# A change to a kernel

A Trainium2 kernel in raw Bass. Each change is traced through the code before it is run; then its result is given, and at the end why.

## The inputs

From the reference program:

~~~python
kernel_name = 'mk_xattn_ffn_d2_seqx_r4_0efcf5'
~~~

The reference program's inputs, by name, type and shape:

~~~text
x: float32 [4, 1024, 256]
ctx_512: float32 [4, 77, 128]
L0_xattn_Wq: float32 [256, 256]
L0_xattn_bq: float32 [256]
L0_xattn_Wk: float32 [128, 256]
L0_xattn_bk: float32 [256]
L0_xattn_Wv: float32 [128, 256]
L0_xattn_bv: float32 [256]
L0_xattn_Wo: float32 [256, 256]
L0_xattn_bo: float32 [256]
L0_ffn_wg: float32 [256, 8]
L0_ffn_w1: float32 [8, 256, 512]
L0_ffn_w3: float32 [8, 256, 512]
L0_ffn_w2: float32 [8, 512, 256]
L1_xattn_Wq: float32 [256, 256]
L1_xattn_Wkv: float32 [512, 128]
L1_xattn_Wo: float32 [256, 256]
L1_ffn_router_W: float32 [256, 15]
L1_ffn_router_b: float32 [15]
L1_ffn_sW1: float32 [256, 256]
L1_ffn_sb1: float32 [256]
L1_ffn_sW2: float32 [256, 256]
L1_ffn_sb2: float32 [256]
L1_ffn_eW1: float32 [15, 256, 256]
L1_ffn_eb1: float32 [15, 256]
L1_ffn_eW2: float32 [15, 256, 256]
L1_ffn_eb2: float32 [15, 256]
~~~

## The kernel

This version passes the check below. Parts that the changes do not touch are left out, as marked.

~~~python
from contextlib import ExitStack
import concourse.bass as bass
from concourse import mybir
ALU = mybir.AluOpType
ACT = mybir.ActivationFunctionType
F32 = mybir.dt.float32
F32R = mybir.dt.float32r
I32 = mybir.dt.int32
BF16 = mybir.dt.bfloat16
AX_X = mybir.AxisListType.X
P = 128
BATCH, SEQ, D = 4, 1024, 256
TOK = BATCH * SEQ
NT = TOK // P
GT = 4
GN = GT * P
NG = TOK // GN
DC = D // P
KV, CTX = 77, 128
H, DH = 16, 16
HC = H // DC
VC = [(0, 6), (6, 11), (11, 16)]
SUMS = 96
EPS = 1e-5
E0, CAP, HID0 = 8, 1024, 512
E1, TOP, HID1 = 15, 3, 256
BLK = 256
NBLK = (TOP * TOK + E1 * (BLK - 1)) // BLK
BANK = 512
class Sem:
    def __init__(self, handle):
        self.handle, self.value = handle, 0
    def now(self):
        return self, self.value
    def mark(self, by):
        self.value += by
        return (self, self.value)
class Lane:
    def __init__(self):
        self.steps, self.seen = [], {}
    def wait(self, *marks):
        for m in marks:
            if m is not None and self.seen.get(m[0], 0) < m[1]:
                self.seen[m[0]] = m[1]
                self.steps.append(lambda eng, m=m: eng.wait_ge(m[0].handle, m[1]))
    def do(self, call, sem=None, by=1):
        if sem is None:
            self.steps.append(call)
            return None
        self.steps.append(lambda eng: call(eng).then_inc(sem.handle, by))
        return sem.mark(by)
    def play(self, eng):
        for s in self.steps:
            s(eng)
class Banks:
    def __init__(self, tensors):
        self.tensors, self.free, self.n = tensors, [None] * len(tensors), 0
    def take(self):
        i = self.n % len(self.tensors)
        self.n += 1
        return i, self.tensors[i], self.free[i]
    def release(self, i, mark):
        self.free[i] = mark
def interleave(*streams):
    live = [[g, n] for g, n in streams]
    while live:
        for item in list(live):
            for _ in range(item[1]):
                try:
                    next(item[0])
                except StopIteration:
                    live.remove(item)
                    break
def f(ap):
    return ap.bitcast(F32)
def build(nc, A, out):
    pe, act, dve, pool, sp = (Lane() for _ in range(5))
    ctx = ExitStack()
    names = {}
    def sem(name):
        if name not in names:
            names[name] = Sem(ctx.enter_context(nc.semaphore("s_" + name)))
        return names[name]
    def sb(stack, name, shape, dt=F32):
        return stack.enter_context(nc.sbuf_tensor(name, shape, dt))
    with ctx:
        bank = [ctx.enter_context(nc.psum_tensor(f"bank{i}", [P, BANK], F32)) for i in range(8)]
        x_sb = sb(ctx, "x_sb", [P, NT, D])
        ident = sb(ctx, "ident", [P, P])
        neg_half = sb(ctx, "neg_half", [P, GT])
        phase_end = sem("phase_end")
        plane_d = nc.dram_tensor("plane_scratch", (TOP * TOK, D), F32, kind="Internal").ap()
        xn_d = nc.dram_tensor("xn_scratch", (TOK, D), F32, kind="Internal").ap()
        acc_d = nc.dram_tensor("acc_scratch", (TOK, D), F32, kind="Internal").ap()
        s_const = sem("const")
        zero = pool.do(lambda e: e.memset(ident[:, :], 0.0), s_const)
        pool.wait(zero)
        pool.do(lambda e: e.affine_select(out=ident[:, :], in_=ident[:, :], compare_op=ALU.not_equal, fill=1.0,
                                          base=0, pattern=[[-1, P]], channel_multiplier=1), s_const)
        const_done = pool.do(lambda e: e.memset(neg_half[:, :], -0.5), s_const)
        x_in = A["x"].rearrange("b (t p) d -> p (b t) d", p=P)
        def load_x(g):
            return [sp.do(lambda e: e.dma_start(x_sb[:, g * GT:(g + 1) * GT, :], x_in[:, g * GT:(g + 1) * GT, :]),
                          sem(f"x_io{g}"), 16)]
        def rows(d):
            return d.rearrange("(t p) d -> p t d", p=P)
        def end_phase():
            for lane in (pe, act, dve, pool, sp):
                lane.do(lambda e: e.drain(), phase_end)
            for lane in (pe, act, dve, pool, sp):
                lane.wait((phase_end, phase_end.value))
        def split_weights(stack, name, source, shape, stage, arrived):
            hi, lo = sb(stack, name + "_hi", shape, F32R), sb(stack, name + "_lo", shape, F32R)
            pool.wait(arrived)
            m = pool.do(lambda e: e.tensor_copy(hi[:], stage), sem("weights"))
            pool.wait(m)
            m = pool.do(lambda e: e.tensor_tensor(lo[:], stage, f(hi[:]), ALU.subtract), sem("weights"))
            return hi, lo, m
        def matmul3(o, w_hi, w_lo, x_hi, x_lo, first, last, done=None):
            pe.do(lambda e: e.matmul(o, w_hi, x_hi, start=first, stop=False))
            pe.do(lambda e: e.matmul(o, w_lo, x_hi, start=False, stop=False))
            return pe.do(lambda e: e.matmul(o, w_hi, x_lo, start=False, stop=last), done)
        def layernorm_steps(g, tmp, xn, ready, free):
            b = g % 2
            stats, mv, rstd = tmp
            dve.wait(*ready)
            for j in range(GT):
                m = dve.do(lambda e, j=j: e.bn_stats(stats[:, b, j, :], x_sb[:, g * GT + j, :]), sem("ln_stats"))
                if j % 2:
                    yield
            dve.wait(m)
            for j in range(GT):
                m = dve.do(lambda e, j=j: e.bn_aggr(mv[:, b, j, :], stats[:, b, j, :]), sem("ln_stats"))
            dve.wait(m)
            m = dve.do(lambda e: e.tensor_scalar(rstd[:, b, 0, :], mv[:, b, :, 1], EPS, None, ALU.add), sem("ln_var"))
            pool.wait(m, const_done)
            rstd_done = pool.do(lambda e: e.tensor_tensor(rstd[:, b, 1, :], rstd[:, b, 0, :], neg_half[:, :], ALU.pow),
                                sem("ln_rstd"))
            yield
            dve.wait(rstd_done, *free)
            for j in range(GT):
                m = dve.do(lambda e, j=j: e.tensor_scalar(xn[:, j, :], x_sb[:, g * GT + j, :], mv[:, b, j, 0:1],
                                                          rstd[:, b, 1, j:j + 1], ALU.subtract, ALU.mult),
                           sem("ln_out"))
                if j % 2:
                    yield
            return m
        def layernorm(*args):
            steps = layernorm_steps(*args)
            while True:
                try:
                    next(steps)
                except StopIteration as end:
                    return end.value
        def transpose_split(banks, src, src_ready, hi, lo, free, what):
            marks = []
            for c in range(DC):
                i, w, bank_free = banks.take()
                pe.wait(bank_free, src_ready, const_done)
                for j in range(GT):
                    m = pe.do(lambda e, w=w, c=c, j=j: e.transpose(w[:, j * P:(j + 1) * P],
                                                                   src[:, j, c * P:(c + 1) * P], ident[:, :]),
                              sem(what + "_T") if j == GT - 1 else None)
                act.wait(m, *free)
                m = act.do(lambda e, w=w, c=c: e.activation(hi[:, c, :], w[:, :], ACT.Copy), sem(what + "_hi"))
                dve.wait(m, *free)
                m = dve.do(lambda e, w=w, c=c: e.tensor_tensor(lo[:, c, :], w[:, :], f(hi[:, c, :]), ALU.subtract),
                           sem(what + "_lo"))
                banks.release(i, m)
                marks.append(m)
                yield
            return marks[-1]
        def attention(L, wq_d, wk_d, wv_d, wo_d, bq_d, bk_d, bv_d, bo_d, load_x):
            xr = [load_x(0)]
            st = ExitStack()
            with st:
# ... lines 177 to 186 left out
                NV = len(VC)
# ... lines 188 to 190 left out
                o_sb = sb(st, n + "o", [P, NV, GN])
                stage = o_sb[:].rearrange("p c n -> p (c n)")[:, 0:(DC + NV) * D].rearrange("p (k n) -> p k n", n=D)
                wk = sb(st, n + "wk", [P, D])
                wv = sb(st, n + "wv", [P, D])
# ... lines 195 to 203 left out
                def load(dst, src, name):
                    return sp.do(lambda e: e.dma_start(dst, src), sem("attn_in_" + name), 16)
                ctx_in = load(ctx_sb[:], A["ctx_512"].rearrange("b s c -> s b c"), "ctx")
                wk_in = load(wk[:], wk_d, "wk")
                wv_in = load(wv[:], wv_d, "wv")
                wq_in = load(stage[:, 0:DC, :], wq_d.rearrange("(c p) n -> p c n", p=P), "wq")
                m = pool.do(lambda e: e.memset(stage[:, DC:, :], 0.0), sem("attn_mask"))
                sp.wait(m)
                for c, (h0, h1) in enumerate(VC):
                    wo_in = load(stage[0:(h1 - h0) * DH, DC + c, :], wo_d[h0 * DH:h1 * DH, :], "wo")
                if bq_d is not None:
                    bq_in = load(qb[:, 0:DC], bq_d, "bq")
                    bk_in = load(qb[:, DC:2 * DC], bk_d, "bk")
                    bo_in = load(bob[:], bo_d.rearrange("(a n) -> a n", a=1).broadcast_to([P, D]), "bo")
                    bv_in = load(bvb[:], bv_d.rearrange("(a n) -> a n", a=1).broadcast_to([KV, D]), "bv")
                else:
                    bq_in = bk_in = dve.do(lambda e: e.memset(qb[:], 0.0), sem("attn_bias"))
                    bv_in = dve.do(lambda e: e.memset(bvb[:], 0.0), sem("attn_bias"))
# ... lines 222 to 225 left out
                pool.wait(m)
                m = pool.do(lambda e: e.affine_select(out=head[:], in_=head[:], compare_op=ALU.is_ge, fill=0.0,
                                                      base=0, pattern=[[-DH, HC]], channel_multiplier=1),
                            sem("attn_mask"))
                pool.wait(m)
                m = pool.do(lambda e: e.affine_select(out=head[:], in_=head[:], compare_op=ALU.is_ge, fill=0.0,
                                                      base=DH - 1, pattern=[[DH, HC]], channel_multiplier=-1),
                            sem("attn_mask"))
                head_done = m
                pool.do(lambda e: e.memset(ones16[:], 1.0), sem("attn_mask"))
                for c, (h0, h1) in enumerate(VC):
                    for base, sign in ((h0 * DH, 1), (DH - 1 - h0 * DH, -1)):
                        pool.wait(sem("attn_mask").now())
                        m = pool.do(lambda e, c=c, base=base, sign=sign: e.affine_select(
                            out=ones16[:, c, :], in_=ones16[:, c, :], compare_op=ALU.is_ge, fill=0.0, base=base,
                            pattern=[[sign, SUMS]], channel_multiplier=-sign * DH), sem("attn_mask"))
                ones16_done = m
# ... lines 243 to 294 left out
                NR = 6
                prob = sb(st, n + "prob", [KV, NR, GN])
                TS = P // H
# ... lines 298 to 301 left out
                M = {("xn", 0): ln0}
                def mark(what, g):
                    return M.get((what, g))
                def norm(g):
                    M["xn", g] = yield from layernorm_steps(g, ln_tmp, xn, xr[g], [mark("xT", g - 1)])
# ... lines 307 to 387 left out
                def pad(b):
                    pool.wait(v_done, mark("pv_p", ((b - 1) * SEQ // GN) * H - 1))
                    for h0, h1 in VC:
                        for h in range(h0, h1):
                            M["vpad", b] = pool.do(lambda e, h=h, col=(h - h0) * DH: e.tensor_copy(
                                vpad[b % 2][:, h, col:col + DH], v_sb[:, b, h * DH:(h + 1) * DH]), sem("attn_pad"))
                def values(g, h):
                    b = g * GN // SEQ
                    k = g * H + h
                    c = [h0 <= h < h1 for h0, h1 in VC].index(True)
                    h0, h1 = VC[c]
                    if h == h0:
                        pv_bank[g, c] = pv.take()
                    i, w, bf = pv_bank[g, c]
                    pe.wait(bf, M["prob", k], M["vpad", b])
                    M["pv_p", k] = pe.do(lambda e: e.matmul(w[:, :], vpad[b % 2][:, h, :], prob[:, k % NR, :],
                                                            start=(h == h0), stop=(h == h1 - 1)), sem("attn_pv_p"))
                def unload(g, c):
                    i, w, _ = pv_bank[g, c]
                    h0, h1 = VC[c]
                    rows = SUMS + h1 - h0
                    act.wait(M["pv_p", g * H + h1 - 1], mark("oT", (g - 1) * NV + c), wo_done)
                    m = act.do(lambda e: e.activation(o_sb[0:rows, c, :], w[0:rows, :], ACT.Copy), sem("attn_o"))
                    pv.release(i, m)
                    M["o", g, c] = m
                    sp.wait(m, mark("recip", g - 1))
                    M["sums", g] = sp.do(lambda e: e.dma_start(
                        sums[h0 * TS:h1 * TS, :], o_sb[SUMS:rows, c, :].rearrange("h (a t) -> h a t", a=TS)),
                        sem("attn_sums"), 16)
                def reciprocals(g):
                    dve.wait(M["sums", g])
                    m = M["recip", g] = dve.do(lambda e: e.reciprocal(recip[:], sums[:]), sem("attn_recip"))
                    dve.wait(m, mark("rh", g - 1))
                    m = dve.do(lambda e: e.tensor_copy(recip_hi[:], recip[:]), sem("attn_recip"))
                    dve.wait(m)
                    m = dve.do(lambda e: e.tensor_tensor(recip_lo[:], recip[:], f(recip_hi[:]), ALU.subtract),
                               sem("attn_recip"))
                    sp.wait(m, mark("rb_p", g - 1))
                    for dst, src in ((rh_hi, recip_hi), (rh_lo, recip_lo)):
                        M["rh", g] = sp.do(lambda e, dst=dst, src=src: e.dma_start(
                            f(dst[:]).rearrange("h (a t) -> h a t", a=TS), f(src[:])), sem("attn_rh"), 16)
# ... lines 429 to 476 left out
                LAG = 2
# ... lines 478 to 533 left out
                OVER, OVER_END = 6, 8
                full = []
                for g in range(NG + 1):
                    over_at = OVER_END if g == NG - 1 else OVER
                    queries, tops = (query(g + 1), maxima(g + 1)) if g + 1 < NG else (none, none)
                    second = norm(g + 2) if g + 2 < NG else none
                    over, rest = (normalise(g - 1), back(g - 1)) if g > 0 else (none, none)
                    for h in range(H):
                        if g < NG:
# ... lines 543 to 567 left out
                end_phase()
            return [[M["x", g]] for g in range(NG)]
        def experts_swiglu(xr):
            st = ExitStack()
            with st:
# ... lines 573 to 576 left out
                with ExitStack() as s2:
# ... lines 578 to 592 left out
                    def norm(g):
                        ts = slice(g * GT, (g + 1) * GT)
                        sp.wait(*xr[g])
                        acc_in.append(sp.do(lambda e: e.dma_start(rows(acc_d)[:, ts, :], x_sb[:, ts, :]),
                                            sem(f"x_io{g}"), 16))
                        normed[g] = yield from layernorm_steps(g, ln_tmp, xn[:, ts, :], xr[g], [])
                        sp.wait(normed[g])
                        xn_outs.append(sp.do(lambda e: e.dma_start(rows(xn_d)[:, ts, :], xn[:, ts, :]),
                                             sem("xn_out"), 16))
                    def turned(g):
                        for c in range(DC):
                            i, w, bf = work.take()
                            pe.wait(bf, normed[g])
                            for j in range(GT):
                                m = pe.do(lambda e, w=w, c=c, j=j: e.transpose(
                                    w[:, j * P:(j + 1) * P], xn[:, g * GT + j, c * P:(c + 1) * P], ident[:, :]),
                                    sem(n + "xT_p") if j == GT - 1 else None)
                            act.wait(m, xT_used[g % 2])
                            m = act.do(lambda e, w=w, c=c: e.activation(xT[g % 2][:, c, :], w[:, :], ACT.Copy),
# ... lines 612 to 614 left out
                    def products(g):
                        pe.wait(xT_done[g], wg_in)
                        for j in range(GT):
                            t = g * GT + j
                            for c in range(DC):
                                m = pe.do(lambda e, c=c, j=j, t=t: e.matmul(
                                    logits[:, t * E0:(t + 1) * E0], xT[g % 2][:, c, j * P:(j + 1) * P], wg[:, c, :],
                                    start=(c == 0), stop=(c == DC - 1)), sem(n + "logits"))
                        xT_used[g % 2] = m
                        return m
                    xT_done = {}
                    ahead = norm(0)
                    for _ in range(3):
                        next(ahead)
                    for g in range(NG):
                        now, ahead = ahead, norm(g + 1) if g + 1 < NG else iter(())
                        for _ in range(3):
                            next(ahead, None)
                        for _ in now:
                            pass
                        turned(g)
                        if g > 0:
                            products(g - 1)
                    m = products(NG - 1)
                    xn_out = xn_outs[-1]
                    def bc(k):
                        return red[:, k, :].rearrange("p (t o) -> p t o", o=1).broadcast_to([P, NT, E0])
                    lgv = logits[:, 0:NT * E0].rearrange("p (t e) -> p t e", e=E0)
                    dve.wait(m)
                    m = dve.do(lambda e: e.tensor_reduce(red[:, 0, :], lgv, AX_X, ALU.max), s_gate)
                    dve.wait(m)
                    m = dve.do(lambda e: e.tensor_tensor(lg[:], lgv, bc(0), ALU.subtract), s_gate)
                    act.wait(m)
                    m = act.do(lambda e: e.activation(lg[:], lg[:], ACT.Exp), sem(n + "exp"))
                    dve.wait(m)
                    m = dve.do(lambda e: e.tensor_reduce(red[:, 1, :], lg[:], AX_X, ALU.add), s_gate)
                    dve.wait(m)
                    m = dve.do(lambda e: e.reciprocal(red[:, 2, :], red[:, 1, :]), s_gate)
                    dve.wait(m)
                    m = dve.do(lambda e: e.tensor_tensor(pr[:], lg[:], bc(2), ALU.mult), s_gate)
                    select_tokens(s2, n, pr, score, slot, m)
                    end_phase()
                ffn_blocks(st, n, score, slot, xn_out, acc_in)
                end_phase()
        NCH = P // E0
        CHT = NT // NCH
        CHN = CHT * P
        def select_tokens(s2, n, pr, score, slot, ready):
            s = sem(n + "sel")
            cb = Banks([bank[3], bank[4]])
            prc = sb(s2, n + "prc", [P, CHT, E0, NCH])
            prT = sb(s2, n + "prT", [P, CHN])
            junk = sb(s2, n + "junk", [P, CHN])
            cnt = sb(s2, n + "cnt", [P, 2])
            cand = sb(s2, n + "cand", [P, 2], I32)
            flip = sb(s2, n + "flip", [P, 1], I32)
            bits = sb(s2, n + "bits", [P, 31], I32)
            same = sb(s2, n + "same", [P, E0, NCH])
            before = sb(s2, n + "before", [P, E0, NCH])
            eq = sb(s2, n + "eq", [P, CHN])
            gt = sb(s2, n + "gt", [P, CHN])
            rank = sb(s2, n + "rank", [P, CHN])
            zeros = sb(s2, n + "zeros", [P, CHN])
            tot = sb(s2, n + "tot", [P, 4])
            k = sem(n + "selc")
            m = pool.do(lambda e: e.memset(same[:], 1.0), k)
            m = pool.do(lambda e: e.memset(zeros[:], 0.0), k)
            pool.wait(m)
            for sgn, base in ((1, 0), (-1, NCH - 1)):
                m = pool.do(lambda e, sgn=sgn, base=base: e.affine_select(
                    out=same[:], in_=same[:], compare_op=ALU.is_ge, fill=0.0, base=base,
                    pattern=[[-sgn * NCH, E0], [0, NCH]], channel_multiplier=sgn), k)
                pool.wait(m)
            m = pool.do(lambda e: e.affine_select(out=before[:], in_=same[:], compare_op=ALU.is_gt, fill=0.0, base=0,
                                                  pattern=[[NCH, E0], [1, NCH]], channel_multiplier=-1), k)
            for b in range(30):
                m = pool.do(lambda e, b=b: e.memset(bits[:, b:b + 1], 1 << b), k)
            consts = m
            same2, before2 = same[:].rearrange("p e c -> p (e c)"), before[:].rearrange("p e c -> p (e c)")
            dve.wait(ready)
            m = dve.do(lambda e: e.tensor_copy(prc[:].rearrange("p j e c -> p e c j"),
                                               pr[:].rearrange("p (c j) e -> p e c j", j=CHT)), s)
            pe.wait(m)
            i, w, bf = cb.take()
            for j in range(CHT):
                m = pe.do(lambda e, w=w, j=j: e.transpose(w[:, j * P:(j + 1) * P],
                                                          prc[:, j, :, :].rearrange("p e c -> p (e c)"), ident[:, :]),
                          sem(n + "selp"))
            dve.wait(m, consts)
            m = dve.do(lambda e, w=w: e.tensor_copy(prT[:], w[:, 0:CHN]), s)
            cb.release(i, m)
            dve.wait(m)
            m = dve.do(lambda e: e.tensor_copy(cand[:, 0:1], bits[:, 29:30]), s)
            for b in range(29, -1, -1):
                dve.wait(m)
                m = dve.do(lambda e: e.tensor_scalar(junk[:], prT[:], cand[:, 0:1].bitcast(F32), None, ALU.is_ge,
                                                     ALU.add, accum_out=cnt[:, 0:1]), s)
                i, w, bf = cb.take()
                pe.wait(m, bf)
                m = pe.do(lambda e, w=w: e.matmul(w[:, 0:1], same2, cnt[:, 0:1], start=True, stop=True),
                          sem(n + "selp"))
                dve.wait(m)
                m = dve.do(lambda e, w=w, b=b: e.tensor_scalar(flip[:], w[:, 0:1], float(CAP), float(1 << b),
                                                               ALU.is_lt, ALU.mult), s)
                cb.release(i, m)
                dve.wait(m)
                if b:
                    m = dve.do(lambda e, b=b: e.scalar_tensor_tensor(
                        out=cand[:, 0:1], in0=flip[:], scalar=bits[:, b - 1:b], in1=cand[:, 0:1],
                        op0=ALU.bitwise_or, op1=ALU.bitwise_xor), s)
                else:
                    m = dve.do(lambda e: e.tensor_tensor(cand[:, 0:1], flip[:], cand[:, 0:1], ALU.bitwise_xor), s)
            thr = cand[:, 0:1].bitcast(F32)
            dve.wait(m)
            dve.do(lambda e: e.tensor_scalar(gt[:], prT[:], thr, None, ALU.is_gt, ALU.add, accum_out=tot[:, 0:1]), s)
            m = dve.do(lambda e: e.tensor_scalar(eq[:], prT[:], thr, None, ALU.is_equal, ALU.add,
                                                 accum_out=tot[:, 1:2]), s)
            i, w, bf = cb.take()
            pe.wait(m, bf)
            pe.do(lambda e, w=w: e.matmul(w[:, 0:1], same2, tot[:, 0:1], start=True, stop=True))
            m1 = pe.do(lambda e, w=w: e.matmul(w[:, 1:2], before2, tot[:, 1:2], start=True, stop=True),
                       sem(n + "selp"))
            dve.wait(m)
            m = dve.do(lambda e: e.tensor_tensor_scan(rank[:], eq[:], zeros[:], 0.0, ALU.add, ALU.add), s)
            dve.wait(m1)
            m2 = dve.do(lambda e, w=w: e.tensor_copy(tot[:, 2:4], w[:, 0:2]), s)
            cb.release(i, m2)
            dve.wait(m2)
            m = dve.do(lambda e: e.tensor_tensor(tot[:, 0:1], tot[:, 2:3], tot[:, 3:4], ALU.add), s)
            dve.wait(m)
            m = dve.do(lambda e: e.tensor_scalar(rank[:], rank[:], tot[:, 0:1], float(CAP), ALU.add, ALU.is_le), s)
            dve.wait(m)
            m = dve.do(lambda e: e.tensor_tensor(eq[:], eq[:], rank[:], ALU.mult), s)
            dve.wait(m)
            m = dve.do(lambda e: e.tensor_tensor(gt[:], gt[:], eq[:], ALU.add), s)
            dve.wait(m)
            m = dve.do(lambda e: e.tensor_tensor_scan(rank[:], gt[:], zeros[:], 0.0, ALU.add, ALU.add), s)
            pe.wait(m)
            i, w, bf = cb.take()
            pe.wait(bf)
            m1 = pe.do(lambda e, w=w: e.matmul(w[:, 0:1], before2, rank[:, CHN - 1:CHN], start=True, stop=True),
                       sem(n + "selp"))
            m = dve.do(lambda e: e.tensor_tensor(prT[:], prT[:], gt[:], ALU.mult), s)
            dve.wait(m1)
            m2 = dve.do(lambda e, w=w: e.tensor_copy(tot[:, 0:1], w[:, 0:1]), s)
            cb.release(i, m2)
            dve.wait(m2)
            m2 = dve.do(lambda e: e.scalar_tensor_tensor(out=rank[:], in0=rank[:], scalar=tot[:, 0:1], in1=gt[:],
                                                         op0=ALU.add, op1=ALU.mult), s)
            for src, dst, off, done in ((prT, score, 0.0, m), (rank, slot, -1.0, m2)):
                i, w, bf = cb.take()
                pe.wait(bf, done)
                for j in range(CHT):
                    m = pe.do(lambda e, w=w, j=j, src=src: e.transpose(w[:, j * P:(j + 1) * P],
                                                                       src[:, j * P:(j + 1) * P], ident[:, :]),
                              sem(n + "selp"))
                dve.wait(m)
                m = dve.do(lambda e, w=w, dst=dst, off=off: e.tensor_scalar(
                    dst[:].rearrange("p (c j) e -> p j e c", j=CHT),
                    w[:, 0:CHN].rearrange("p (j e c) -> p j e c", j=CHT, e=E0), off, None, ALU.add), s)
                cb.release(i, m)
        def ffn_blocks(st, n, score, slot, xn_out, acc_in):
            tb, ab, yb, lb = Banks(bank[0:2]), Banks(bank[2:5]), Banks(bank[5:7]), Banks(bank[7:8])
            HCH = HID0 // P
            ST = CAP // P
            NBE = ST // GT
            NB = E0 * NBE
            LT = 8
# ... lines 783 to 791 left out
            cols = (DC * HID0, DC * HID0, HCH * D)
            stage = sb(st, n + "stage", [P, sum(cols)])
            wts = [(sb(st, n + f"w_hi{i}", [P, sum(cols)], F32R), sb(st, n + f"w_lo{i}", [P, sum(cols)], F32R))
                   for i in range(2)]
            iota_row = sb(st, n + "iota_row", [P, P])
            tok_id = sb(st, n + "tok_id", [P, NT])
            slot_i = sb(st, n + "slot_i", [P, NT, E0], I32)
            slot_col = sb(st, n + "slot_col", [P, NT, E0], I32)
            slot_row = sb(st, n + "slot_row", [P, NT, E0], I32)
            in_col = sb(st, n + "in_col", [P, NT, ST])
            score_hi = sb(st, n + "score_hi", [P, NT], F32R)
            score_lo = sb(st, n + "score_lo", [P, NT])
            payload = sb(st, n + "payload", [P, NT, 3, ST], F32R)
            in_row = [sb(st, n + f"in_row{i}", [P, LT, P], F32R) for i in range(2)]
            ids = sb(st, n + "ids", [P, E0, ST], I32)
            weight = sb(st, n + "weight", [P, E0, ST])
            M = {}
            def mark(*k):
                return M.get(k)
            s_iota = sem(n + "iota")
            pool.do(lambda q: q.iota(iota_row[:], [[1, P]], base=0, channel_multiplier=0,
                                     allow_small_or_imprecise_dtypes=True), s_iota)
            iota_done = pool.do(lambda q: q.iota(tok_id[:], [[P, NT]], base=0, channel_multiplier=1,
                                                 allow_small_or_imprecise_dtypes=True), s_iota)
            s_list = sem(n + "list")
            m = dve.do(lambda q: q.tensor_copy(slot_i[:], slot[:]), s_list)
# ... lines 818 to 821 left out
            def over_cols(a):
                return a.rearrange("p (t o) -> p t o", o=1).broadcast_to([P, NT, ST])
            def lists(e):
                dve.wait(slots_done, iota_done, mark("list_p", e - 1))
                m = dve.do(lambda q: q.tensor_tensor(
                    in_col[:], over_cols(slot_col[:, :, e]),
                    iota_row[:, 0:ST].rearrange("p (o a) -> p o a", o=1).broadcast_to([P, NT, ST]), ALU.is_equal),
                    s_list)
                m = dve.do(lambda q: q.tensor_copy(score_hi[:], score[:, :, e]), s_list)
                dve.wait(m)
                m = dve.do(lambda q: q.tensor_tensor(score_lo[:], score[:, :, e], f(score_hi[:]), ALU.subtract),
                           s_list)
                dve.wait(m)
                for k, v in enumerate((tok_id[:], f(score_hi[:]), score_lo[:])):
                    m = dve.do(lambda q, k=k, v=v: q.tensor_tensor(payload[:, :, k, :], in_col[:], over_cols(v),
                                                                   ALU.mult), s_list)
                yield
                il, w, bf = lb.take()
                def rows_of(s0):
                    b = s0 // LT % 2
                    dve.wait(mark("in_row_p", b))
                    return dve.do(lambda q: q.tensor_tensor(
                        in_row[b][:], slot_row[:, s0:s0 + LT, e].rearrange("p (t o) -> p t o", o=1)
                        .broadcast_to([P, LT, P]),
                        iota_row[:].rearrange("p (o r) -> p o r", o=1).broadcast_to([P, LT, P]), ALU.is_equal),
                        s_list)
                ahead = rows_of(0)
                yield
                for s0 in range(0, NT, LT):
                    b = s0 // LT % 2
                    now, ahead = ahead, rows_of(s0 + LT) if s0 + LT < NT else None
                    pe.wait(bf, now)
                    for t in range(s0, s0 + LT):
# ... lines 855 to 869 left out
            def gather(i):
                e, half = divmod(i, NBE)
                pool.wait(xn_out, M["ids", e], mark("xs", i - 3))
                for j in range(GT):
                    a = half * GT + j
                    m = pool.do(lambda q, j=j, a=a: q.indirect_dma_start(
                        out=xg[i % 3][:, j, :], out_offset=None, in_=xn_d,
                        in_offset=bass.IndirectOffsetOnAxis(ap=ids[:, e, a:a + 1], axis=0)),
                        sem(n + f"gather{i % 3}"), 16)
                M["xg", i] = m
            def weights(e):
                at = 0
                for k, name in enumerate(("w1", "w3", "w2")):
# ... lines 883 to 885 left out
                    arrived = sp.do(lambda q, dst=dst, src=src: q.dma_start(dst, src), sem(n + "stage" + name), 16)
                    hi, lo = (t[:, at:at + cols[k]] for t in wts[e % 2])
                    raw = stage[:, at:at + cols[k]]
                    act.wait(arrived, mark("y_p", (e - 1) * NBE - 1))
                    m = act.do(lambda q, hi=hi, raw=raw: q.activation(hi, raw, ACT.Copy), sem(n + "w_hi"))
                    pool.wait(m)
# ... lines 892 to 895 left out
            def wview(e, k, part):
                at = sum(cols[:k])
                return wts[e % 2][part][:, at:at + cols[k]].rearrange("p (c n) -> p c n", n=HID0 if k < 2 else D)
            def load(i):
                e, half = divmod(i, NBE)
                dve.wait(M["xg", i], M["weight", e], mark("xT", i - 1))
                for j in range(GT):
                    m = dve.do(lambda q, j=j: q.tensor_scalar(xs[:, j, :], xg[i % 3][:, j, :],
                                                              weight[:, e, half * GT + j:half * GT + j + 1], None,
                                                              ALU.mult), sem(n + "xs"))
                M["xs", i] = m
                yield
                m = yield from transpose_split(tb, xs, m, xT[i % 2][0], xT[i % 2][1], [mark("h_p", i - 2)], n + "x")
                M["xT", i] = m
            def hidden(i):
# ... lines 911 to 913 left out
                for m_ in range(HCH):
# ... lines 915 to 917 left out
                    for k, w, bf in ((0, wa, fa), (1, wb, fb)):
# ... lines 919 to 922 left out
                        if k == 0:
                            act.wait(m, mark("h32", i, m_ - 2) if m_ > 1 else mark("h32", i - 1, m_ + HCH - 2))
                            ms = act.do(lambda q, w=w, m_=m_: q.activation(silu[m_ % 2][:], w[:, :], ACT.Silu),
                                        sem(n + "silu"))
                            ab.release(ia, ms)
                    M["h_p", i] = m
                    dve.wait(m, ms, mark("h_hi", i, m_ - 2) if m_ > 1 else mark("h_hi", i - 1, m_ + HCH - 2))
                    m = dve.do(lambda q, w=wb, m_=m_: q.tensor_tensor(h32[m_ % 2][:], silu[m_ % 2][:], w[:, :],
                                                                     ALU.mult), sem(n + "h32"))
# ... lines 932 to 959 left out
            def scatter(i):
                e, half = divmod(i, NBE)
                pool.wait(*acc_in, mark("scatter", e * NBE - 1), mark("scatter", e * NBE - 2))
                for j in range(GT):
                    a = half * GT + j
                    pool.wait(M["y", i, j])
                    m = pool.do(lambda q, j=j, a=a: q.indirect_dma_start(
                        out=acc_d, out_offset=bass.IndirectOffsetOnAxis(ap=ids[:, e, a:a + 1], axis=0),
                        in_=y_sb[i % 2][:, j, :], in_offset=None, compute_op=ALU.add), sem(n + f"scatter{i % 2}"), 16)
                M["scatter", i] = m
# ... lines 970 to 1001 left out
        def experts_relu(xr):
            n = "e1_"
            NE = E1 + 1
            CB = BLK // P
            NSC = NBLK * CB
            n1, n2 = DC, HID1 // P
            st = ExitStack()
            with st:
# ... lines 1010 to 1020 left out
                M = {}
                def mark(*k):
                    return M.get(k)
                with ExitStack() as s2:
# ... lines 1025 to 1040 left out
                    def fetch(k):
                        b = k % 2
                        src1, src2 = ((A["L1_ffn_sW1"], A["L1_ffn_sW2"]) if k == 0 else
                                      (A["L1_ffn_eW1"][k - 1], A["L1_ffn_eW2"][k - 1]))
                        sp.wait(mark("w", k - 2))
                        sp.do(lambda e: e.dma_start(stage[b][:, 0:n1, :], src1.rearrange("(c p) n -> p c n", p=P)),
                              sem(n + f"stage{b}"), 16)
                        M["stage", k] = sp.do(lambda e: e.dma_start(stage[b][:, n1:, :],
                                                                    src2.rearrange("(c p) n -> p c n", p=P)),
                                              sem(n + f"stage{b}"), 16)
                    def split(k):
                        b = k % 2
                        hi, lo = (sw_hi[:], sw_lo[:]) if k == 0 else (w_hi[:, k - 1, :, :], w_lo[:, k - 1, :, :])
                        act.wait(M["stage", k])
                        m = act.do(lambda e: e.activation(hi, stage[b][:], ACT.Copy), sem(n + "w_hi"))
                        pool.wait(m)
                        M["w", k] = pool.do(lambda e: e.tensor_tensor(lo, stage[b][:], f(hi), ALU.subtract),
                                            sem(n + "w_lo"))
                    def norm(g):
                        m = yield from layernorm_steps(g, ln_tmp, xn[g % 2], xr[g],
                                                       [mark("xT_p", g - 2), mark("xn_out", g - 2), mark("braw")])
                        M["ln", g] = m
# ... lines 1063 to 1214 left out
                    def gather(i):
                        pool.wait(M["xn_out", NG - 1], M["xn_out", NG - 2], mark("xT_p", "b", i - 4))
                        for j in range(CB):
                            a = i * CB + j
                            m = pool.do(lambda e, j=j, a=a: e.indirect_dma_start(
                                out=xg[i % 4][:, j, :], out_offset=None, in_=xn_d,
                                in_offset=bass.IndirectOffsetOnAxis(ap=gather_id[:, a:a + 1], axis=0)),
                                sem(n + f"gather{i % 4}"), 16)
                        M["xg", i] = m
# ... lines 1224 to 1235 left out
                                   sem(n + what + "_hi"))
# ... lines 1237 to 1239 left out
                                   sem(n + what + "_lo"))
# ... lines 1241 to 1248 left out
                            def at(t, c):
                                return lambda: t[:, bass.ds(expert[i], 1), k0 + c, :].rearrange("p o n -> p (o n)")
# ... lines 1251 to 1260 left out
                    def hidden(i):
                        k, w, m = product(hb, xT[i % 2], M["xT", i], 0, 0, "h_p", i)
                        act.wait(m, mark("hT_p", "b", i - 2))
                        m = act.do(lambda e, w=w: e.activation(hidden32[i % 2][:].rearrange("p j n -> p (j n)"), w[:, :],
                                                               ACT.Relu), sem(n + "h32"))
                        hb.release(k, m)
                        M["h32", i] = m
                    def output(i):
                        k, w, m = product(yb, hT[i % 2], M["hT", i], n1, 1, "y_p", i)
                        dve.wait(m, mark("scatter", i - 3))
                        m = dve.do(lambda e, w=w: e.tensor_copy(y_sb[i % 3][:].rearrange("p j n -> p (j n)"), w[:, :]),
                                   sem(n + "y"))
                        yb.release(k, m)
                        M["y", i] = m
                    def scatter(i):
                        pool.wait(M["y", i])
                        for j in range(CB):
                            a = i * CB + j
                            m = pool.do(lambda e, j=j, a=a: e.indirect_dma_start(
                                out=plane_d, out_offset=bass.IndirectOffsetOnAxis(ap=scatter_id[:, a:a + 1], axis=0),
                                in_=y_sb[i % 3][:, j, :], in_offset=None, bounds_check=TOP * TOK - 1,
                                oob_is_err=False), sem(n + f"scatter{i % 3}"), 16)
                        M["scatter", i] = m
# ... lines 1284 to 1303 left out
            with ExitStack() as s2:
# ... lines 1305 to 1307 left out
                def load_choices(g):
                    sp.wait(used.get(g - 3))
                    for k in range(TOP):
                        arrived[g] = sp.do(lambda e, k=k: e.dma_start(
                            yc[g % 3][:, k, :, :], rows(plane_d[k * TOK:(k + 1) * TOK, :])[:, g * GT:(g + 1) * GT, :]),
                            sem(n + f"yc{g % 3}"), 16)
                load_choices(0)
                load_choices(1)
                for g in range(NG):
                    if g + 2 < NG:
                        load_choices(g + 2)
                    dve.wait(arrived[g])
                    for k in range(TOP):
                        for j in range(GT):
# ... lines 1322 to 1331 left out
        def route(s2, n, logit, ready, gates, gather_id, scatter_id, block_expert, pick,
# ... lines 1333 to 1336 left out
            def step(fn, *marks):
                dve.wait(last[0], *marks)
                last[0] = dve.do(fn, s)
# ... lines 1340 to 1345 left out
            cnt = sb(s2, n + "cnt", [P, 6, E1])
# ... lines 1347 to 1353 left out
            LT = 8
# ... lines 1355 to 1369 left out
            def bc(a):
                return a.rearrange("p (t o) -> p t o", o=1).broadcast_to([P, NT, E1])
# ... lines 1372 to 1463 left out
        def load_x_back(g):
            ts = slice(g * GT, (g + 1) * GT)
            sp.wait(*added)
            return [sp.do(lambda e: e.dma_start(x_sb[:, ts, :], rows(acc_d)[:, ts, :]), sem(f"x_io{g}"), 16)]
# ... lines 1468 to 1474 left out
        def _(eng):
            sp.play(eng)
        @block.gpsimd
        def _(eng):
            pool.play(eng)
        @block.scalar
        def _(eng):
            act.play(eng)
        @block.vector
        def _(eng):
            dve.play(eng)
        @block.tensor
        def _(eng):
            pe.play(eng)
_DIRECT = ["x", "ctx_512", "L0_xattn_Wq", "L0_xattn_bq", "L0_xattn_Wk", "L0_xattn_bk", "L0_xattn_Wv", "L0_xattn_bv",
# ... lines 1490 to 1492 left out
def kernel(**inputs):
# ... lines 1494 to 1505 left out
    for name, a in laid.items():
        arrays[f"in_{name}"] = np.ascontiguousarray(a)
        aps[name] = nc.dram_tensor(f"in_{name}", a.shape, mybir.dt.from_np(a.dtype), kind="ExternalInput").ap()
    out = nc.dram_tensor("out_x", (BATCH, SEQ, D), F32, kind="ExternalOutput").ap()
# ... lines 1510 to 1513 left out
~~~

## The check

Each version is built for the chip and then run in the instruction-level simulator with its race detector on. The run must end, and the outputs must be finite and agree with the reference within bounds. A version can fail by a data race, a semaphore race, a deadlock, NaN or inf, wrong values, a read of memory that it has not written, or a refusal by the build. The simulator fills memory that was never written with NaN and refuses most reads of bytes that still belong to an earlier tile. The race detector takes semaphore waits and drains, with what follows from them, as order. Queue order serves between TensorE's matmuls and transposes, except in the row-tile case below; on another engine it does not order a compute instruction's write after an earlier compute instruction's read, whatever the distance. It also counts as data races, when nothing orders them, two engines on one PSUM bank and 32-partition quadrant, reads included; two matmuls from different row tiles of one tiling mode into one bank and quadrant; and two Pool instructions in which different Q7 cores both read or both write the same 16 partitions, the cores being counted from each operand's start partition. A wait on an engine's compute instruction covers its earlier compute instructions. Most reads of SBUF or PSUM bytes last written under another tensor's name are refused, padding included.

## Change 1, to the kernel above

~~~diff
--- before.py
+++ after.py
@@ -109,13 +109,6 @@
                 lane.do(lambda e: e.drain(), phase_end)
             for lane in (pe, act, dve, pool, sp):
                 lane.wait((phase_end, phase_end.value))
-        def split_weights(stack, name, source, shape, stage, arrived):
-            hi, lo = sb(stack, name + "_hi", shape, F32R), sb(stack, name + "_lo", shape, F32R)
-            pool.wait(arrived)
-            m = pool.do(lambda e: e.tensor_copy(hi[:], stage), sem("weights"))
-            pool.wait(m)
-            m = pool.do(lambda e: e.tensor_tensor(lo[:], stage, f(hi[:]), ALU.subtract), sem("weights"))
-            return hi, lo, m
         def matmul3(o, w_hi, w_lo, x_hi, x_lo, first, last, done=None):
             pe.do(lambda e: e.matmul(o, w_hi, x_hi, start=first, stop=False))
             pe.do(lambda e: e.matmul(o, w_lo, x_hi, start=False, stop=False))
@@ -664,11 +657,14 @@
             cb = Banks([bank[3], bank[4]])
             prc = sb(s2, n + "prc", [P, CHT, E0, NCH])
             prT = sb(s2, n + "prT", [P, CHN])
-            junk = sb(s2, n + "junk", [P, CHN])
-            cnt = sb(s2, n + "cnt", [P, 2])
-            cand = sb(s2, n + "cand", [P, 2], I32)
-            flip = sb(s2, n + "flip", [P, 1], I32)
-            bits = sb(s2, n + "bits", [P, 31], I32)
+            junk = sb(s2, n + "junk", [P, 3, CHN])
+            cnt = sb(s2, n + "cnt", [P, 3])
+            reach = sb(s2, n + "reach", [P, 3])
+            found = sb(s2, n + "found", [P, 1], I32)
+            cand = sb(s2, n + "cand", [P, 3], I32)
+            digit = sb(s2, n + "digit", [P, 1])
+            digit_i = sb(s2, n + "digit_i", [P, 1], I32)
+            steps = sb(s2, n + "steps", [P, 15, 3], I32)
             same = sb(s2, n + "same", [P, E0, NCH])
             before = sb(s2, n + "before", [P, E0, NCH])
             eq = sb(s2, n + "eq", [P, CHN])
@@ -687,8 +683,9 @@
                 pool.wait(m)
             m = pool.do(lambda e: e.affine_select(out=before[:], in_=same[:], compare_op=ALU.is_gt, fill=0.0, base=0,
                                                   pattern=[[NCH, E0], [1, NCH]], channel_multiplier=-1), k)
-            for b in range(30):
-                m = pool.do(lambda e, b=b: e.memset(bits[:, b:b + 1], 1 << b), k)
+            for b in range(15):
+                for v in range(3):
+                    m = pool.do(lambda e, b=b, v=v: e.memset(steps[:, b, v:v + 1], (v + 1) << 2 * b), k)
             consts = m
             same2, before2 = same[:].rearrange("p e c -> p (e c)"), before[:].rearrange("p e c -> p (e c)")
             dve.wait(ready)
@@ -704,27 +701,30 @@
             m = dve.do(lambda e, w=w: e.tensor_copy(prT[:], w[:, 0:CHN]), s)
             cb.release(i, m)
             dve.wait(m)
-            m = dve.do(lambda e: e.tensor_copy(cand[:, 0:1], bits[:, 29:30]), s)
-            for b in range(29, -1, -1):
+            dve.do(lambda e: e.tensor_copy(cand[:], steps[:, 14, :]), s)
+            m = dve.do(lambda e: e.memset(found[:], 0), s)
+            for b in range(14, -1, -1):
                 dve.wait(m)
-                m = dve.do(lambda e: e.tensor_scalar(junk[:], prT[:], cand[:, 0:1].bitcast(F32), None, ALU.is_ge,
-                                                     ALU.add, accum_out=cnt[:, 0:1]), s)
+                for v in range(3):
+                    m = dve.do(lambda e, v=v: e.tensor_scalar(junk[:, v, :], prT[:], cand[:, v:v + 1].bitcast(F32), None,
+                                                              ALU.is_ge, ALU.add, accum_out=cnt[:, v:v + 1]), s)
                 i, w, bf = cb.take()
                 pe.wait(m, bf)
-                m = pe.do(lambda e, w=w: e.matmul(w[:, 0:1], same2, cnt[:, 0:1], start=True, stop=True),
-                          sem(n + "selp"))
+                m = pe.do(lambda e, w=w: e.matmul(w[:, 0:3], same2, cnt[:], start=True, stop=True), sem(n + "selp"))
                 dve.wait(m)
-                m = dve.do(lambda e, w=w, b=b: e.tensor_scalar(flip[:], w[:, 0:1], float(CAP), float(1 << b),
-                                                               ALU.is_lt, ALU.mult), s)
+                m = dve.do(lambda e, w=w: e.tensor_scalar(reach[:], w[:, 0:3], float(CAP), None, ALU.is_ge, ALU.add,
+                                                          accum_out=digit[:]), s)
                 cb.release(i, m)
+                dve.wait(m)
+                m = dve.do(lambda e, b=b: e.tensor_scalar(digit_i[:], digit[:], float(1 << 2 * b), None, ALU.mult), s)
                 dve.wait(m)
                 if b:
                     m = dve.do(lambda e, b=b: e.scalar_tensor_tensor(
-                        out=cand[:, 0:1], in0=flip[:], scalar=bits[:, b - 1:b], in1=cand[:, 0:1],
-                        op0=ALU.bitwise_or, op1=ALU.bitwise_xor), s)
-                else:
-                    m = dve.do(lambda e: e.tensor_tensor(cand[:, 0:1], flip[:], cand[:, 0:1], ALU.bitwise_xor), s)
-            thr = cand[:, 0:1].bitcast(F32)
+                        out=cand[:], in0=steps[:, b - 1, :], scalar=digit_i[:], in1=found[:].broadcast_to([P, 3]),
+                        op0=ALU.bitwise_or, op1=ALU.bitwise_or), s)
+                    dve.wait(m)
+                m = dve.do(lambda e: e.tensor_tensor(found[:], digit_i[:], found[:], ALU.bitwise_or), s)
+            thr = found[:].bitcast(F32)
             dve.wait(m)
             dve.do(lambda e: e.tensor_scalar(gt[:], prT[:], thr, None, ALU.is_gt, ALU.add, accum_out=tot[:, 0:1]), s)
             m = dve.do(lambda e: e.tensor_scalar(eq[:], prT[:], thr, None, ALU.is_equal, ALU.add,
~~~

### Trace

1. The diff, hunk by hunk.
   - `split_weights` is deleted. It touched semaphore "weights" and allocated `_hi`/`_lo` only when called.
   - `junk` becomes [P,3,CHN], `cnt` [P,3], `cand` [P,3] I32. `flip` and `bits` go. `reach`, `found`, `digit`, `digit_i` and `steps` [P,15,3] I32 arrive.
   - The Pool constants become 45 memsets of `steps` on `selc`.
   - The search takes 15 trips instead of 30: three counts, a 3-column matmul, `reach` with `accum_out=digit[:]`, `digit_i`, then `cand` and `found`.
   - `thr` is read from `found`. `cb` is taken 15 times instead of 30.

2. Is anything lost with `split_weights`? No printed line calls it or names `sem("weights")`. The relu stage has its own `split(k)`, and swiglu its own `weights(e)`. The body computes nothing until called, and its `source` argument is unused. Parts of the attention body are left out, so a call there cannot be read; no printed line shows one.

3. Sizes. NT = 32, NCH = 128 // 8 = 16, CHT = 2, CHN = 256. `junk` grows from 1024 to 3072 bytes per partition, `steps` is 180 bytes against 124 for `bits`, and the rest adds a few words. Growth is about 2.1 KB within `s2`, whose large printed neighbour is a 32 KB `xn` beside the 32 KB `x_sb`. The total cannot be formed, and the growth is small. `s2` closes before `ffn_blocks` allocates, so its peak does not rise.

4. Constants. `(v + 1) << 2 * b` parses as (v+1) << (2b). b = 0 gives 1, 2, 3; b = 7 gives 16384, 32768, 49152; b = 14 gives 0x10000000, 0x20000000, 0x30000000. Each has at most two significant bits, so even an fp32 path holds it exactly. The memsets write disjoint words, and all start at partition 0, so the same Q7 core serves the same partitions in each. On `selc`: 2 memsets, 2 selects, 1 `before`, 45 memsets, ending at 50. `consts` is the last mark, and `dve.wait(m, consts)` stands before the first read of `steps`. That wait covers the earlier 44 as well as `before` and `same`.

5. Start of the search. `tensor_copy(cand[:], steps[:, 14, :])` and `memset(found[:], 0)` write different tensors. Could the first count read an unfinished `cand`? The Trainium skill says that queue order on VectorE does not make a read after write safe. `m` is the memset's mark on `s`, and `dve.wait(m)` at the head of the loop covers the copy before it too. All three columns of `cand` are written, and all of `found`.

6. Trip b = 14. Three counts write `junk[:, 0..2, :]` and `cnt[:, 0..2]`, disjoint places, with `cand[:, v:v+1].bitcast(F32)` as a [P,1] scalar. No wait stands between them, and none reads another's output. PE waits on the third mark, covering all three. The matmul has `same2` [128,128] and `cnt[:]` [128,3], all fp32, with output `w[:, 0:3]`: 12 bytes of one bank. `same2` groups the 16 chunk rows of each expert, so each partition gets its expert's three counts. Every column of `cnt` has been written.

7. DVE waits for PE, then computes `reach` from `w[:, 0:3]` as count >= 1024, adding the three flags into `digit`. One tensor input is in PSUM and the outputs are in SBUF, which is legal. Is op1 = add with a None second scalar here a sum of flags? It is the form of the counting line just above, whose accumulator must give a count for the algorithm to work. `reach` is not read later. The next `dve.wait(m)` guards `digit`, read by the `digit_i` line.

8. `digit_i` = digit × float(1 << 2b). At b = 14 the largest is 3 × 268435456 = 805306368, exact in fp32 and inside int32. At b = 0 it is 0 to 3. The output is I32, so the store is a numeric conversion of an exact integer, as the removed `flip` line did up to 1 << 29.

9. New candidates: `steps[:, 13, :] | digit_i | found`. The inputs, the [P,1] scalar and the output are all I32. The Trainium skill says that bit-vector mode carries 32-bit lanes and 4-byte pointer scalars as raw bits, so 0x3xxxxxxx patterns survive. `found[:].broadcast_to([P, 3])` is a step-0 free dimension on a [P,1] source; no destination repeats an element. All start in quadrant 0, so the two-input quadrant hazard does not arise.

10. Could `found` be overwritten while the candidate line reads it? `dve.wait(m)` under `if b:` stands between. At b = 0 that branch is skipped, and the wait on `digit_i` already stands before the update. The in-place `found` has the same access pattern for input and output. The next trip's head wait is on the `found` mark, covering `cand` too.

11. Overwrites across trips. `cnt` of b = 13 is written after DVE waited for the PE matmul that read it. `cand` is rewritten after the three counts, whose marks PE awaited and whose result DVE then awaited. `digit_i` is rewritten after the wait on its reader, the `found` update. `junk` is written again after waits covering the former trip.

12. Value. Is the digit sum the right digit? Candidates rise with v, positive float patterns order as integers, and counts fall monotonically, so the flags are a prefix such as 1,1,0 and their sum is the largest reached digit. Suppose digits 3 and 2 come at b = 14 and 13: found = 0x30000000, then 0x38000000. Trip 13 tests 0x34000000, 0x38000000 and 0x3C000000. A middle trip b = 7 ORs in bits 15:14. The last, b = 0, ORs in bits 1:0. The result is the largest pattern with count >= CAP, the same as bitwise descent over bits 29 to 0. The largest tested pattern is 0x3FFFFFFF, below 2.0, never NaN.

13. Banks. The prT transpose takes index 0 (bank 3). The trips take n = 1 to 15, b = 14 on bank 4 and b = 0 on bank 4. The `tot` matmuls then take n = 16, bank 3; formerly n = 31, bank 4. Does the parity shift open a conflict? That take waits `bf`, released by b = 1's `reach` on bank 3. The `before2` matmul takes n = 17, bank 4, after b = 0's `reach`. The last two transposes take banks 3 and 4 and wait on the two `m2` copies. Each reader is thus ordered before the next PE write.

14. After the loop, `dve.wait(m)` covers the b = 0 `found` update before `thr` is read by `gt` and `eq`. `found` is never rewritten. Semaphore `s` is raised by DVE alone and `selp` by PE alone, and no wait needs a later increment, so no cycle or ambiguous wait appears.

15. Weighing. No printed line yields a fault. The riskiest new access is the rewrite of `found` after its broadcast read, closed by `dve.wait(m)` inside `if b:`. The residual doubts are an unseen call of `split_weights` and the builder's acceptance of the broadcast operand. The forecast is a pass.

Verdict before the run: it passes the check (chance of passing: 90 in 100).

### Result

The version passed the check.

## Why change 1 passed

A near version failed with a data race:

~~~text
RaceCondition: Single-core race (core 0)
WRITE(e0_junk) without proper synchronization with prior op WRITE(e0_junk) which is DVE instruction #494, but this WRITE is only synchronized with DVE instructions through #493.
Prior Instruction I-5750 : DVE TensorScalarPtr wait:S[s_e0_sel]>=4 out=[dt.float32@e0_junk_set:[[256, 128], [1, 256]], dt.float32@e0_cnt_set:[[3, 128], [1, 1]]] in=[dt.float32@e0_prT_set:[[256, 128], [1, 256]], dt.float32@e0_cand_set:[[3, 128], [1, 1]]] op0=AluOpType.is_ge reverse0=False op1=AluOpType.add reverse1=False apply_transpose=False is_tensor_scalar_addr=False is_scalar_tensor_tensor=False is_tensor_tensor_scan=False negate_second_output=False  update:S[s_e0_sel]++1
[cut]
~~~

From that version to this one:

~~~diff
--- before.py
+++ after.py
@@ -658,5 +658,5 @@
             prc = sb(s2, n + "prc", [P, CHT, E0, NCH])
             prT = sb(s2, n + "prT", [P, CHN])
-            junk = sb(s2, n + "junk", [P, CHN])
+            junk = sb(s2, n + "junk", [P, 3, CHN])
             cnt = sb(s2, n + "cnt", [P, 3])
             reach = sb(s2, n + "reach", [P, 3])
@@ -707,5 +707,5 @@
                 dve.wait(m)
                 for v in range(3):
-                    m = dve.do(lambda e, v=v: e.tensor_scalar(junk[:], prT[:], cand[:, v:v + 1].bitcast(F32), None,
+                    m = dve.do(lambda e, v=v: e.tensor_scalar(junk[:, v, :], prT[:], cand[:, v:v + 1].bitcast(F32), None,
                                                               ALU.is_ge, ALU.add, accum_out=cnt[:, v:v + 1]), s)
                 i, w, bf = cb.take()
~~~

The place where this change could most easily have broken is the run of three counts inside `for v in range(3):`. They are three DVE instructions with no wait between them. The near version gave all three `junk[:]`. Its message names DVE instruction #494, with `wait:S[s_e0_sel]>=4` and outputs `e0_junk` and `e0_cnt`. Mark 4 is the `found` memset: it follows the `prc` copy, the `prT` copy and the `cand` copy. #494 is therefore the first count of trip b = 14. The later write, likely the v = 1 count since the message is cut, was ordered only through #493.

The rule comes from the message: two DVE writes of the same bytes need a semaphore wait or drain, and queue order does not serve. The skill page states the hazard for a same-engine read after a write.

`junk = sb(s2, n + "junk", [P, 3, CHN])` with `junk[:, v, :]` gives each count its own 256 columns. `accum_out=cnt[:, v:v + 1]` already did so for the counts. Across trips, DVE waits for the matmul, which waited for the third count, so `junk` is safely rewritten. `junk` is never read, so harm on a chip from the near version is doubtful; not run.

The trace in hindsight. The forecast was right. Step 6 decided it: it saw the three counts without a wait and found `junk[:, 0..2, :]` and `cnt[:, 0..2]` disjoint. Step 11 closed the rewrite in the next trip. Step 15 ranked the `found` rewrite as riskiest, while the near version broke at `junk`. Recounted: `selc` ends at 50, the trips take n = 1 to 15, the `tot` matmuls take n = 16 on bank 3, and the largest product is 805306368. Step 2 rested partly on left-out attention lines and step 3 on a total that is not printed. The result settles both, and also the broadcast operand and the accumulate form in step 7.

To carry over. When one DVE instruction becomes several with no wait between them, check every output for overlap, including a scratch result that nothing reads beside the `accum_out` column.
